# A change to a kernel

A Trainium2 kernel in raw Bass. Each change is traced through the code before it is run; then its result is given, and at the end why.

## The inputs

From the reference program:

~~~python
kernel_name = 'mk_adj_resnorm_d4_adj_128_6c685b'
~~~

The reference program's inputs, by name, type and shape:

~~~text
x: float32 [16, 1024, 128]
adj: float32 [16, 1024, 1024]
nodemask: int32 [16, 1024]
L0_gnn_U: float32 [128, 128]
L1_gnn_Wv: float32 [128, 128]
L1_gnn_bv: float32 [128]
L1_gnn_Wk: float32 [128, 128]
L1_gnn_bk: float32 [128]
L1_gnn_Wq: float32 [128, 128]
L1_gnn_bq: float32 [128]
L2_gnn_W: float32 [128, 128]
L2_gnn_a: float32 [4, 64]
L3_gnn_Wr1: float32 [128, 128]
L3_gnn_Wx1: float32 [128, 128]
L3_gnn_b1: float32 [128]
L3_gnn_g1: float32 [128]
L3_gnn_be1: float32 [128]
L3_gnn_Wr2: float32 [128, 128]
L3_gnn_Wx2: float32 [128, 128]
L3_gnn_b2: float32 [128]
L3_gnn_g2: float32 [128]
L3_gnn_be2: float32 [128]
L3_gnn_Wr3: float32 [128, 128]
L3_gnn_Wx3: float32 [128, 128]
L3_gnn_b3: float32 [128]
L3_gnn_g3: float32 [128]
L3_gnn_be3: float32 [128]
L3_gnn_Wl: float32 [384, 128]
L3_gnn_bl: float32 [128]
~~~

## The kernel

This version passes the check below. Parts that the changes do not touch are left out, as marked.

~~~python
from contextlib import ExitStack
import concourse.bass as bass
from concourse import mybir
G, N, D = 16, 1024, 128
P = 128
T = N // P
HALF = N // 2
HEADS = 4
# ... lines 9 to 14 stand in the diff
W32 = 32
CH = N // W32
QB = 2
GROUP = 4 * QB
# ... lines 19 to 29 stand in the diff
PLAN = (2, 1, 1, 1, 1, 1, 1, 2, 1, 1, 0, 2, 2, 2, 2)
PLAN_LATE = (0, 0, 0, 0, 0, 0, 0, 0, 0, 2, 2, 4, 4, 4, 4)
PLAN_LAST = PLAN[:9] + (3, 2, 2, 2)
TILES2 = HEADS * T
# ... lines 34 to 39 left out
def layers_0_to_2(nc, S):
    f32, bf16, f16 = mybir.dt.float32, mybir.dt.bfloat16, mybir.dt.float16
    u8, i32 = mybir.dt.uint8, mybir.dt.int32
    ALU, ACT, AX = mybir.AluOpType, mybir.ActivationFunctionType, mybir.AxisListType
# ... lines 44 to 50 stand in the diff
            return ctx.enter_context(nc.sbuf_tensor(name, shape, dt))
        def sem(name):
            return ctx.enter_context(nc.semaphore(name))
        bigI = sb("bigI", [P, P], bf16)
        ones0 = sb("ones0", [P, P], bf16)
        negbig = sb("negbig", [P, HALF], bf16)
        u0 = sb("u0", [P, D], f32)
        wt = sb("wt", [P, 4, D], f32)
        wext = sb("wext", [P, D + 2 * HEADS], f32)
# ... lines 60 to 76 stand in the diff
        agg = qT[:, :].rearrange("p (t c) -> p t c", t=T)
        vo = sb("vo", [P, T, D + 1], f32)
# ... lines 79 to 85 stand in the diff
        stats = sb("stats", [P, T, 6], f32)
        mv = sb("mv", [P, T, 2], f32)
        std = sb("std", [P, T], f32)
        shift = sb("shift", [P, T], f32)
        mx = sb("mx", [P, 2, T], f32)
        smax = sb("smax", [P, HEADS], f32)
        gmax = sb("gmax", [P, HEADS], f32)
        sc = sb("sc", [P, 3, T, HEADS], f32)
        ex = sb("ex", [P, 4, T, HEADS], f32)
        comb = sb("comb", [P, 2, T, 33], f32)
        M32 = sb("M32", [P, CH, QB, N // 4], i32)
        M = M32[:, :, :, :].rearrange("p s g c -> p (s g c)").bitcast(u8).rearrange("p (s g c) -> p s g c", s=CH, g=QB)
        mrow_i = sb("mrow_i", [P, QB, CH], i32)
        bias = sb("bias", [P, QB, CH], f32)
# ... lines 100 to 111 left out
        num, even_up, big, first, last, after = (small[:, i, :] for i in range(6))
# ... lines 113 to 124 left out
        ps = ctx.enter_context(nc.psum_tensor("ps", [P, SLOTS, N], f32))
        s_const = sem("const_ready")
        s_turn = sem("gpsimd_waited")
        s_w = sem("weights_loaded")
# ... lines 129 to 133 left out
        read = {k: sem(f"{k}_read") for k in counts(USES)}
# ... lines 135 to 142 left out
        s_xn = sem("xn_ready")
# ... lines 144 to 147 left out
        s_gmax = sem("src_max_everywhere")
        s_sc = sem("exponents_ready")
        s_ex = sem("exponentials_ready")
# ... lines 151 to 160 stand in the diff
        s_dil = sem("dilation_done")
        s_Mst = sem("dilation_stored")
        cn = counts(USES)
        def done(b, kind, i=0):
            return (b + (1 if kind in USES_START else -1 if kind == "x3t" else 0)) * cn[kind] + (i + 1)
        def norm(b, layer, last):
            return 3 * b + {1: 2, 0: 3, 2: 3 if last else 4}[layer]
        def half_of(b, par):
            return b * 8 + (16 - 8 * par)
        def nth(b, kind_count, i=0):
            return b * kind_count + (i + 1)
        block = ctx.enter_context(nc.Block())
        @block.sync
        def _(sp):
            for i, w in enumerate((Wv, Wk, Wq, W2)):
                sp.dma_start(wload[:, i, :], w).then_inc(s_w, 16)
            sp.dma_start(u0[:, :], U0).then_inc(s_w, 16)
# ... lines 178 to 184 stand in the diff
                                 a2[h, DH * e:DH * e + DH].rearrange("(d o) -> d o", o=1)).then_inc(s_w, 16)
            def load(b, par):
                sp.dma_start(xns[par][:, :, :], x[b].rearrange("(t p) d -> p t d", p=P)).then_inc(s_x[par], 16)
            def graph(b, par, last=False, more=True):
                sp.wait_ge(s_xn, norm(b, 2, last))
                sp.dma_start(x3_dram[b].rearrange("(t p) d -> p t d", p=P), xns[par][:, :, :]).then_inc(s_xnst, 16)
                sp.wait_ge(read["x3t"], nth(b, 1))
# ... lines 192 to 215 left out
            store_dilation(1)
            sp.wait_ge(s_Mst, 16 * G)
            sp.wait_ge(s_xnst, 16 * G)
# ... lines 219 to 229 stand in the diff
            GP.memset(eps_t[:, :], EPS)
# ... lines 231 to 237 stand in the diff
            for q in range(4):
                u = upper[32 * q:32 * q + 32, :, :]
                GP.affine_select(out=u, in_=u, compare_op=ALU.is_ge, fill=1.0, base=0,
                                 pattern=[[0, QB], [-1, W32]], channel_multiplier=1)
                gp.drain()
                u = lower[32 * q:32 * q + 32, :, :]
                GP.affine_select(out=u, in_=u, compare_op=ALU.is_ge, fill=1.0, base=0,
                                 pattern=[[0, QB], [1, W32]], channel_multiplier=-1)
                gp.drain()
            GP.tensor_copy(ident16[:, :], ident[:, :])
            GP.tensor_scalar(bigI[:, :], ident[:, :], BIG, None, ALU.mult)
            gp.drain().then_inc(s_const, 1)
            def wait(semaphore, value):
                gp.wait_ge(semaphore, value)
                gp.sem_inc(s_turn, 1)
            def load_adj(b, par, first_one=False):
                if not first_one:
                    gp.wait_ge(s_used, (b - 1) * TILES2)
                gp.dma_start(adjb[par][:, :, :], adj[b].rearrange("(t p) c -> p t c", p=P)).then_inc(s_adj[par], 16)
            def load_dilation(half):
                for q in range(4):
                    for g in range(QB):
                        b = GROUP * half + QB * q + g
                        gp.dma_start(M[32 * q:32 * q + 32, :, g, :],
                                     adj[b].rearrange("(s r) c -> r s c", r=W32)).then_inc(s_M, 16)
                        gp.dma_start(mrow_i[32 * q:32 * q + 32, g, :], mask_rows[b]).then_inc(s_M, 16)
            def graph(b, par, more=True, second_half=False):
                for i in range(T):
                    wait(read["s"], done(b, "s", i))
                    GP.tensor_scalar(pN[:, i % 2, :], pN[:, i % 2, :], 1.0, None, ALU.min)
                    gp.drain().then_inc(s_clamped, 1)
                if second_half:
                    wait(s_Mst, 16 * GROUP)
                    load_dilation(1)
                wait(s_smax, nth(b, 1))
# ... lines 273 to 280 stand in the diff
            load_adj(0, 0, True)
            load_adj(1, 1, True)
            load_dilation(0)
            with gp.Fori(0, G // 4) as pair:
# ... lines 285 to 288 left out
            with gp.Fori(1, G // 4 - 1) as pair:
                for par in range(2):
                    graph(pair * 2 + (GROUP + par), par)
            for par in range(2):
                graph(G - 2 + par, par, more=False)
# ... lines 294 to 300 stand in the diff
            pe.wait_ge(s_wtc, 1)
            PE.matmul(ps[:, 1, 0:2 * HEADS], wt[:, 3, :], ablk[:, :], start=True, stop=True).then_inc(s_wa, 1)
            pe.wait_ge(s_wac, 1)
            def ring(b, uses, before):
                at = [0]
                def slot():
                    n = at[0]
                    at[0] += 1
                    if n >= RING:
                        pe.wait_ge(read[uses[n - RING]], done(b, uses[n - RING], number(uses, n - RING)))
                    elif before == USES_START:
                        pe.wait_ge(read["agg"], 2)
                    elif before:
                        m = max(m for m in range(len(before)) if m % RING == n)
                        pe.wait_ge(read[before[m]], done(b - 1, before[m], number(before, m)))
                    return ps[:, n % RING, :]
                return slot
            def transposes(slot, kind, src):
                o = slot()
                for t in range(T):
                    ins = PE.transpose(o[:, P * t:P * t + P], src[:, t, :], ident[:, :])
                ins.then_inc(full[kind], 1)
            def x_times_u(b, par, slot):
# ... lines 324 to 326 left out
                pe.wait_ge(read["xt"], nth(b, 1))
                for t in range(T):
                    ins = PE.matmul(o[:, P * t:P * t + P], xTs[par][:, P * t:P * t + P], u0[:, :], start=True, stop=True)
                ins.then_inc(full["y"], 1)
            def aggregate(b, par, slot):
                pe.wait_ge(s_adj[par], half_of(b, par))
                pe.wait_ge(s_parts, nth(b, 3, 2))
                for i in range(T):
# ... lines 335 to 337 left out
                    for j in range(T):
                        w = adjb[par][:, j, P * i:P * i + P]
                        PE.matmul(o[:, r:r + 129], w, y3[:, 0, j, :], start=(j == 0), stop=False)
                        PE.matmul(o[:, r:r + 128], w, y3[:, 1, j, 0:D], start=False, stop=False)
                        ins = PE.matmul(o[:, r:r + 128], w, y3[:, 2, j, 0:D], start=False, stop=(j == T - 1))
                    if i % 4 == 3:
                        ins.then_inc(full["agg"], 1)
            def graph(b, par, before=USES, last=False):
                first = before == USES_START
                uses = uses_of(first, last)
                slot = ring(b, uses, before)
                xn, xT = xns[par], xTs[par]
                pe.wait_ge(s_xn, 1 if first else b * 3)
                transposes(slot, "x1t", xn)
                for kind, w in (("q", 2), ("k", 1)):
                    o = slot()
                    pe.wait_ge(read["x1t"], nth(b, 1))
                    for c in range(2):
                        ins = PE.matmul(o[:, HALF * c:HALF * c + HALF], wt[:, w, :], xT[:, HALF * c:HALF * c + HALF],
                                        start=True, stop=True)
                    ins.then_inc(full[kind], 1)
# ... lines 359 to 365 stand in the diff
                def scores(i):
                    o = slot()
                    for c in range(2):
                        cols = slice(HALF * c, HALF * c + HALF)
                        PE.matmul(o[:, cols], ones0[:, :], negbig[:, :], start=True, stop=False)
                        PE.matmul(o[:, cols], bigI[:, :], adjb[par][:, i, cols], start=False, stop=False)
                        ins = PE.matmul(o[:, cols], qT[:, P * i:P * i + P], kT[:, cols], start=False, stop=True)
# ... lines 373 to 381 stand in the diff
                    for j in range(T):
                        ins = PE.transpose(o[:, P * j:P * j + P], pN[:, i % 2, P * j:P * j + P], ident[:, :])
                    ins.then_inc(full["t"], 1)
# ... lines 385 to 387 left out
                    pe.wait_ge(read["t"], nth(b, T, i))
                    if i == 0:
                        pe.wait_ge(read["v"], nth(b, 1))
# ... lines 391 to 396 stand in the diff
                transposes(slot, "x2t", xn)
                for t in range(T):
                    if t % 4 == 0:
                        o = slot()
                    if t == 0:
                        pe.wait_ge(read["x2t"], nth(b, 1))
                    r = 256 * (t % 4)
                    ins = PE.matmul(o[:, r:r + D + 2 * HEADS], xT[:, P * t:P * t + P], wext[:, :], start=True, stop=True)
                    if t % 4 == 3:
                        ins.then_inc(full["wh"], 1)
                def dst_scores(h):
                    o = slot()
                    for c in range(2):
                        ins = PE.matmul(o[:, HALF * c:HALF * c + HALF], wab[:, h, :], xT[:, HALF * c:HALF * c + HALF],
                                        start=True, stop=True)
                    ins.then_inc(full["sj"], 1)
                def head(h):
                    o = ps[:, HEAD_SLOT, :]
                    if h > 0:
                        pe.wait_ge(s_phr, nth(b, HEADS, h - 1))
                    elif not first:
                        pe.wait_ge(s_phr, b * HEADS)
                    for i in range(T):
                        if i < TP:
                            pe.wait_ge(s_ind, nth(b, HEADS * TP, TP * h + i))
                        else:
# ... lines 423 to 447 stand in the diff
            start = ring(-1, USES_START, None)
            x_times_u(0, 0, start)
            aggregate(0, 0, start)
            graph(0, 0, before=USES_START)
            graph(1, 1, before=uses_of(first=True))
# ... lines 453 to 457 left out
            pe.wait_ge(s_xn, norm(G - 1, 2, True))
            transposes(lambda: ps[:, HEAD_SLOT, :], "x3t", xns[1])
        @block.scalar
        def _(act):
            act.wait_ge(s_wt, 1)
            A.copy(wt[:, :, :], ps[:, 0, 0:4 * P].rearrange("p (i d) -> p i d", i=4))
            A.copy(wext[:, 0:D], wload[:, 3, :])
            act.drain().then_inc(s_wtc, 1)
            act.wait_ge(s_wa, 1)
            A.copy(wext[:, D:D + 2 * HEADS], ps[:, 1, 0:2 * HEADS])
            act.drain()
            for h in range(HEADS):
                A.copy(wab[:, h, :], wext[:, D + HEADS + h:D + HEADS + h + 1].broadcast_to([P, P]))
            act.drain().then_inc(s_wac, 1)
            def ring(b, uses):
                at = [0]
                def slot(kind):
                    n = uses.index(kind, at[0])
                    at[0] = n + 1
                    act.wait_ge(full[kind], done(b, kind, number(uses, n)))
                    return ps[:, n % RING, :]
                return slot
            def deviation(count):
                act.wait_ge(s_var, count)
                A.activation(std[:, :], mv[:, :, 1], ACT.Sqrt, bias=eps_t[:, 0:1]).then_inc(s_std, 1)
            def normalise(count, xn):
# ... lines 484 to 486 left out
                act.drain().then_inc(s_xn, 1)
            def copy_xt(b, par, slot):
                if not isinstance(b, int) or b > 1:
                    act.wait_ge(s_hT, (b - 1) * 16)
                A.copy(xTs[par][:, :], slot("xt")).then_inc(read["xt"], 1)
            def y_first(slot):
                A.copy(y3[:, 0, :, 0:D], slot("y").rearrange("p (t d) -> p t d", t=T)).then_inc(s_parts, 1)
            def y_next(b, s):
                act.wait_ge(s_yrest, nth(b, 2, s - 1))
                A.copy(y3[:, s, :, 0:D], y_rest).then_inc(s_parts, 1)
            def relu_agg(b, slot):
                for c in range(2):
                    a = slot("agg").rearrange("p (t d) -> p t d", t=4)
                    act.wait_ge(s_aggd, nth(b, 2, c))
                    for t in range(4):
                        A.activation(agg[:, 4 * c + t, :], a[:, t, 0:D], ACT.Relu, scale=odn[:, 4 * c + t:4 * c + t + 1])
                    act.drain().then_inc(read["agg"], 1)
            def graph(b, par, first_one=False, last=False):
                uses = uses_of(first_one, last)
                slot = ring(b, uses)
                xn, xT = xns[par], xTs[par]
                A.copy(xT[:, :], slot("x1t")).then_inc(read["x1t"], 1)
                A.activation(qT[:, :], slot("q"), ACT.Relu, bias=bqk[:, 0:1]).then_inc(read["q"], 1)
                A.activation(kT[:, :], slot("k"), ACT.Relu, bias=bqk[:, 1:2]).then_inc(read["k"], 1)
                A.activation(vo[:, :, 0:D], slot("v").rearrange("p (t d) -> p t d", t=T), ACT.Relu).then_inc(read["v"], 1)
                uses_of_s = [n for n, kind in enumerate(uses) if kind == "s"]
                def exponentials(i):
                    if i >= 2:
                        act.wait_ge(full["t"], nth(b, T, i - 2))
                    act.wait_ge(s_nmx, nth(b, T, i))
                    A.activation(pN[:, i % 2, :], ps[:, uses_of_s[i] % RING, :], ACT.Exp, bias=mx[:, 1, i:i + 1])\
                        .then_inc(read["s"], 1)
                if not first_one:
                    deviation(norm(b - 1, 2, False))
                exponentials(0)
# ... lines 522 to 532 stand in the diff
                if not last:
                    copy_xt(b + 1, 1 - par, slot)
                deviation(norm(b, 1, last))
                if not last:
                    y_first(slot)
                normalise(norm(b, 1, last), xn)
                if not last:
                    y_next(b + 1, 1)
                A.copy(xT[:, :], slot("x2t")).then_inc(read["x2t"], 1)
                if not last:
                    y_next(b + 1, 2)
                for c in range(2):
# ... lines 545 to 568 stand in the diff
                            act.wait_ge(s_va, nth(b, 2, k))
                        else:
                            act.wait_ge(s_vb, nth(b, 4, 2 * (s - 1) + k))
                        A.copy(vs[:, :, s, two, :], va[:, :, two, :]).then_inc(s_vh, 1)
# ... lines 573 to 581 stand in the diff
                        normalise(norm(b, 0, last), xns[1 - par])
            start = ring(-1, USES_START)
            copy_xt(0, 0, start)
# ... lines 585 to 589 left out
            normalise(1, xns[0])
            graph(0, 0, first_one=True)
# ... lines 592 to 597 left out
            deviation(norm(G - 1, 2, True))
            normalise(norm(G - 1, 2, True), xns[1])
            act.wait_ge(full["x3t"], G)
            A.copy(xTs[1][:, :], ps[:, HEAD_SLOT, :]).then_inc(read["x3t"], 1)
        @block.vector
        def _(v):
# ... lines 604 to 723 left out
            def ring(b, uses):
                at = [0]
                def slot(kind):
                    n = uses.index(kind, at[0])
                    at[0] = n + 1
                    v.wait_ge(full[kind], done(b, kind, number(uses, n)))
                    return ps[:, n % RING, :]
# ... lines 731 to 745 left out
            def y_parts(b, slot):
# ... lines 747 to 749 left out
                V.tensor_tensor(y_rest, y, y3[:, 0, :, 0:D], ALU.subtract).then_inc(read["y"], 1)
# ... lines 751 to 757 left out
            def add_aggregate(b, xn):
                v.wait_ge(read["agg"], nth(b, 2, 1))
                V.tensor_tensor(xn[:, :, :], xn[:, :, :], agg, ALU.add)
            def graph(b, par, t0, plan=PLAN, first=False, last=False):
# ... lines 762 to 776 left out
                def row_max(i):
                    V.reduce_max(mx[:, 0, i:i + 1], slot("s"), AX.X)
                    v.drain()
                    V.tensor_scalar(mx[:, 1, i:i + 1], mx[:, 0, i:i + 1], CLAMP, -1.0, ALU.min, ALU.mult).then_inc(s_nmx, 1)
                uses_of_o = [n for n, kind in enumerate(uses) if kind == "o"]
                def add_attended(i):
                    v.wait_ge(full["o"], done(b, "o", i))
# ... lines 784 to 786 left out
                    V.scalar_tensor_tensor(xn[:, i, :], o[:, 0:D], cden[:, i:i + 1], xn[:, i, :], ALU.mult, ALU.add)\
                        .then_inc(read["o"], 1)
# ... lines 789 to 802 left out
                v.wait_ge(read["wh"], nth(b, cn["wh"], 1))
# ... lines 804 to 807 left out
                top = gmax[:, :].unsqueeze(1).broadcast_to([P, T, HEADS])
                V.tensor_tensor(sc[:, 0], wh[:, :, D:D + HEADS], top, ALU.subtract)
                V.tensor_tensor(sc[:, 2], wh[:, :, D + HEADS:D + 2 * HEADS], top, ALU.add)
# ... lines 811 to 816 left out
                whh = wh[:, :, 0:D].rearrange("p t (h c) -> p t h c", h=HEADS)
                for two in HALVES:
                    for e in range(2):
                        V.tensor_tensor(va[:, :, two, 33 * e:33 * e + DH], whh[:, :, two, :],
                                        ex[:, e, :, two].unsqueeze(3).broadcast_to([P, T, HEADS // 2, DH]), ALU.mult)
                        V.tensor_copy(va[:, :, two, 33 * e + DH], ex[:, e, :, two])
                    v.drain().then_inc(s_va, 1)
                for s in range(2):
                    for k, two in enumerate(HALVES):
                        v.wait_ge(s_vh, nth(b, 6, 2 * s + k))
                        V.tensor_tensor(va[:, :, two, :], va[:, :, two, :], vs[:, :, s, two, :], ALU.subtract)
# ... lines 828 to 843 stand in the diff
                    v.drain()
                    V.reciprocal(cden[:, :], comb[:, 0, :, DH])
                    v.drain()
                    V.tensor_tensor(comb[:, 0, :, 0:DH], comb[:, 0, :, 0:DH],
                                    cden[:, :].unsqueeze(2).broadcast_to([P, T, DH]), ALU.mult)
                    v.drain()
                    V.tensor_tensor(xn[:, :, DH * h:DH * h + DH], xn[:, :, DH * h:DH * h + DH], comb[:, 0, :, 0:DH], ALU.add)
# ... lines 851 to 854 left out
                for h in range(HEADS):
                    mask(h)
                    if h == 1 and not last:
                        add_aggregate(b + 1, xns[1 - par])
                        moments(xns[1 - par])
                    fill()
                    combine(h)
                    if h == 1 and not last:
                        scale_and_shift(norm(b, 0, last))
# ... lines 864 to 866 left out
            def start_half(half):
                v.wait_ge(s_M, 32 * GROUP * (half + 1))
                V.tensor_scalar(bias[:, :, :], mrow_i[:, :, :], 0.0, -1.0e5, ALU.is_equal, ALU.mult)
                v.drain()
# ... lines 871 to 876 stand in the diff
                degrees(start, c)
            add_aggregate(0, xns[0])
            moments(xns[0])
            scale_and_shift(1)
            start_half(0)
            graph(0, 0, 0, first=True)
# ... lines 883 to 894 left out
            scale_and_shift(norm(G - 1, 2, True))
            v.drain().then_inc(s_dil, 1)
def layer_3(nc, S):
    f32, bf16, u8, i32 = mybir.dt.float32, mybir.dt.bfloat16, mybir.dt.uint8, mybir.dt.int32
# ... lines 899 to 905 stand in the diff
        def sb(name, shape, dt):
            return ctx.enter_context(nc.sbuf_tensor(name, shape, dt))
        def sem(name):
            return ctx.enter_context(nc.semaphore(name))
# ... lines 910 to 919 left out
        ad = [sb(f"ad{i}", [P, T, N], bf16) for i in range(2)]
        adt = [sb(f"adt{i}", [P, T, N], bf16) for i in range(2)]
        hin = [sb(f"hin{i}", [P, L, N], f32) for i in range(2)]
        hout = [sb(f"hout{i}", [P, N], f32) for i in range(2)]
        rest = sb("rest3", [P, T, D], f32)
# ... lines 925 to 931 stand in the diff
        shift = sb("shift3", [P, T], f32)
        rden = sb("rden3", [P, T], f32)
        ss = sb("ss", [P, T], f32)
# ... lines 935 to 943 left out
        ps = ctx.enter_context(nc.psum_tensor("ps3", [P, 4 * N], f32))
        GROUPS = 3
        RT_AT = 7 * HALF
        def agg_at(i):
            return HALF * (4 + i // 3) + (D + 1) * (i % 3)
        def yz(c):
            return ps[:, N * c:N * c + N].rearrange("p (t d) -> p t d", t=4)
# ... lines 951 to 957 left out
        s_w = sem("sage_weights_loaded")
# ... lines 959 to 984 left out
        def nth(g, count, i=0):
            return g * count + (i + 1)
# ... lines 987 to 1002 left out
        def adt_tiles(eng, copy, b, par, start, which, done):
# ... lines 1004 to 1006 left out
            for j in range(which, T, 2):
                eng.wait_ge(full["adt"], nth(b, T, j))
                copy(adt[par][:, j, :], ps[:, N * which:N * which + N]).then_inc(done, 1)
        block = ctx.enter_context(nc.Block())
        @block.sync
        def _(sp):
            sp.dma_start(mask_i[:, :, :], mask_tiles).then_inc(s_w, 16)
            for l, (Wr, Wx, b, g, be) in enumerate(blocks):
                sp.dma_start(wrx[:, l, 0:D], Wr).then_inc(s_w, 16)
                sp.dma_start(wrx[:, l, D:2 * D], Wx).then_inc(s_w, 16)
                sp.dma_start(wl[:, l, :], Wl[D * l:D * l + D, :]).then_inc(s_w, 16)
                sp.dma_start(gb[:, l, 0:1], g.rearrange("(d o) -> d o", o=1)).then_inc(s_w, 16)
                sp.dma_start(gb[:, l, 1:2], be.rearrange("(d o) -> d o", o=1)).then_inc(s_w, 16)
            sp.wait_ge(S.zeroed, 1)
            for l, (Wr, Wx, b, g, be) in enumerate(blocks):
                sp.dma_start(brow[0:1, l, D:2 * D], b.rearrange("(o d) -> o d", o=1)).then_inc(s_w, 16)
            sp.dma_start(brow[0:1, L, 0:D], bl.rearrange("(o d) -> o d", o=1)).then_inc(s_w, 16)
            for l in range(L):
                def store(b, par, peeled):
                    g = b + l * G
                    if l == 0:
                        sp.wait_ge(s_adt_a, nth(g, T // 2, T // 2 - 1))
                        sp.wait_ge(s_adt_v, nth(g, T // 2, T // 2 - 1))
                        sp.dma_start(S.adt_dram[b], adt[par][:, :, :]).then_inc(s_adts[par], 16)
                    sp.wait_ge(read_rt, nth(g, 2, 1))
                    sp.dma_start(S.h_dram[l + 1, b], hout[par][:, :]).then_inc(s_hs[par], 16)
                each_graph(sp, store)
            def final(b, par, peeled):
# ... lines 1035 to 1040 left out
                for l in range(L):
                    sp.dma_start(hin[par][:, l, :], S.h_dram[l + 1, b]).then_inc(s_pin[par], 16)
                sp.dma_start(x3[par][:, :, :], S.x3_dram[b].rearrange("(t p) d -> p t d", p=P)).then_inc(s_pin[par], 16)
                if not peeled:
                    final_store(b - 2, par)
            def final_store(b, par):
                sp.wait_ge(s_out, nth(b, 1))
                sp.dma_start(S.out[b].rearrange("(t p) d -> p t d", p=P), xo[par][:, :, :]).then_inc(s_st[par], 16)
            each_graph(sp, final)
            for par in range(2):
                final_store(G - 2 + par, par)
            for par in range(2):
                sp.wait_ge(s_st[par], 8 * G)
# ... lines 1054 to 1064 stand in the diff
                if l > 0:
                    gp.wait_ge(s_hs[par], even(g - G, par))
                if l > 0 or not peeled:
                    gp.wait_ge(full["yz"], (g - 1) * 2)
                gp.dma_start(hin[par][:, 0, :], S.h_dram[l, b]).then_inc(s_hin[par], 16)
            def graph(b, par, peeled):
                load_h(0, b, par, peeled)
                if not peeled:
                    gp.wait_ge(full["adt"], (b - 1) * T)
                gp.dma_start(ad[par][:, :, :], S.dilated[b].rearrange("(t p) c -> p t c", p=P)).then_inc(s_ad[par], 16)
            each_graph(gp, graph)
            for l in range(1, L):
                def later(b, par, peeled):
                    load_h(l, b, par, peeled)
                    gp.wait_ge(full["agg"], (b + (l * G - 1)) * GROUPS)
                    gp.dma_start(adt[par][:, :, :], S.adt_dram[b]).then_inc(s_adt[par], 16)
                if l == 1:
                    for par in range(2):
                        gp.wait_ge(s_adts[par], 8 * G)
                each_graph(gp, later)
        @block.tensor
        def _(pe):
            pe.wait_ge(s_w, 16 * (1 + 5 * L + L + 1))
            pe.wait_ge(S.zeroed, 1)
            PE.matmul(ps[:, 0:2 * D], row0[:, :], brow[:, 0, :], start=True, stop=True).then_inc(s_crow, 1)
            pe.wait_ge(s_crowc, 1)
            for l in range(L):
                def transform(b, par, start):
                    g = b + l * G
                    if l == 0:
                        pe.wait_ge(s_ad[par], even(b, par))
                        for j in range(T):
# ... lines 1097 to 1101 left out
                            for i in range(T):
                                ins = PE.matmul(ps[:, (j % 2) * N + P * i:(j % 2) * N + P * i + P],
                                                ad[par][:, i, P * j:P * j + P], ident16[:, :], start=True, stop=True)
                            ins.then_inc(full["adt"], 1)
                    pe.wait_ge(s_hin[par], even(g, par))
                    w = wrx[:, 0, :] if l == 0 else wrx_s[:, :]
                    for c in range(2):
# ... lines 1109 to 1113 left out
                        for t in range(4 * c, 4 * c + 4):
                            o = ps[:, 2 * D * t:2 * D * t + 2 * D]
                            PE.matmul(o, hin[par][:, 0, P * t:P * t + P], w, start=True, stop=False)
                            ins = PE.matmul(o, ones3[:, :], crow3[:, :], start=False, stop=True)
                        ins.then_inc(full["yz"], 1)
                def transpose_half(b, par, half):
# ... lines 1120 to 1125 left out
                    for t in range(4):
                        ins = PE.transpose(ps[:, RT_AT + P * t:RT_AT + P * t + P], z[par][:, 4 * half + t, :], ident[:, :])
                    ins.then_inc(full["rt"], 1)
                def aggregate(b, par, tiles, start):
                    g = b + l * G
                    for i in tiles:
# ... lines 1132 to 1141 left out
                        for j in range(T):
# ... lines 1143 to 1145 left out
                            ins = PE.matmul(ps[:, r:r + 128], wj, y3[par][:, 2, j, 0:D], start=False, stop=(j == T - 1))
                        if i % 3 == 2 or i == T - 1:
                            ins.then_inc(full["agg"], 1)
# ... lines 1149 to 1160 left out
                if l < L - 1:
                    PE.matmul(ps[:, 0:2 * D], betas[:, l, :], wrx[:, l + 1, :], start=True, stop=False)
                    PE.matmul(ps[:, 0:2 * D], row0[:, :], brow[:, l + 1, :], start=False, stop=True).then_inc(s_crow, 1)
                else:
                    for m in range(L):
                        PE.matmul(ps[:, 0:D], betas[:, m, :], wl[:, m, :], start=(m == 0), stop=(m == L - 1))
                    PE.matmul(ps[:, N:N + D], row0[:, :], brow[:, L, 0:D], start=True, stop=True).then_inc(s_crow, 1)
                pe.wait_ge(s_crowc, l + 2)
            def final(b, par, peeled):
# ... lines 1170 to 1172 left out
                for t in range(T):
# ... lines 1174 to 1176 left out
                    ins = PE.matmul(o, ones3[:, :], crow3[:, 0:D], start=False, stop=True)
                ins.then_inc(s_pp, 1)
            each_graph(pe, final)
        @block.scalar
        def _(act):
            for l in range(L):
                def rounded(b, par, start):
# ... lines 1184 to 1188 left out
                    for c in range(2):
                        act.wait_ge(full["yz"], nth(g, 2, c))
                        A.copy(y3[par][:, 0, 4 * c:4 * c + 4, 0:D], yz(c)[:, :, 0:D]).then_inc(s_y0, 1)
                def other_parts(b, par):
                    g = b + l * G
                    act.wait_ge(s_rest, nth(g, 2, 0))
                    A.copy(y3[par][:, 1, :, 0:D], rest[:, :, :]).then_inc(s_y1, 1)
                    act.wait_ge(s_rest, nth(g, 2, 1))
                    A.copy(y3[par][:, 2, :, 0:D], rest[:, :, :]).then_inc(s_y2, 1)
                def evacuated(b, par):
                    g = b + l * G
                    for c in range(2):
                        act.wait_ge(read_yz_v, nth(g, 2, c))
                        A.copy(z[par][:, 4 * c:4 * c + 4, :], yz(c)[:, :, D:2 * D]).then_inc(read_yz_a, 1)
# ... lines 1203 to 1236 left out
                A.activation(bn[:, 3:4], bn[:, 2:3], ACT.Sqrt, bias=eps_t[:, 0:1]).then_inc(s_bns, 1)
            def final(b, par, peeled):
                act.wait_ge(s_var, nth(b, 1))
                A.activation(std[:, :], mv[:, :, 1], ACT.Sqrt, bias=eps_t[:, 0:1]).then_inc(s_std, 1)
                act.wait_ge(s_shift, nth(b, 1))
                for t in range(T):
                    A.activation(xo[par][:, t, :], xo[par][:, t, :], ACT.Identity, bias=shift[:, t:t + 1],
                                 scale=rden[:, t:t + 1])
# ... lines 1245 to 1247 left out
        def _(v):
            for par in range(2):
                V.memset(y3[par][:, 0, :, D:D + 1], 1.0)
            v.wait_ge(s_w, 16 * (1 + 5 * L + L + 1))
# ... lines 1252 to 1262 left out
            v.wait_ge(S.zeroed, 1)
            crow_parts(2 * D, 1)
            v.sem_inc(s_crowc, 1)
            for l in range(L):
                def remainders(b, par, start):
# ... lines 1268 to 1272 left out
                    for c in range(2):
                        v.wait_ge(s_y0, nth(g, 2, c))
                        V.tensor_tensor(rest[:, 4 * c:4 * c + 4, :], yz(c)[:, :, 0:D], y3[par][:, 0, 4 * c:4 * c + 4, 0:D],
                                        ALU.subtract).then_inc(read_yz_v, 1)
# ... lines 1277 to 1280 left out
                def graph(b, par, start=False, last=False):
# ... lines 1282 to 1285 left out
                    for k in range(GROUPS):
                        tiles = range(3 * k, min(3 * k + 3, T))
# ... lines 1288 to 1338 left out
            def final(b, par, peeled):
# ... lines 1340 to 1350 left out
                for t in range(T):
                    V.scalar_tensor_tensor(xf[:, t, :], xf[:, t, :], mcol[:, t:t + 1], x3[par][:, t, :], ALU.mult, ALU.add)
# ... lines 1353 to 1364 left out
                V.scalar_tensor_tensor(shift[:, :], mv[:, :, 0], -1.0, rden[:, :], ALU.mult, ALU.mult)
                v.drain().then_inc(s_shift, 1)
            each_graph(v, final)
def build(nc, S):
    f32, bf16, u8 = mybir.dt.float32, mybir.dt.bfloat16, mybir.dt.uint8
    S.dilated = nc.dram_tensor("dilated", [G, N, N], u8, kind="Internal").ap()
    S.adt_dram = nc.dram_tensor("adt_dram", [G, P, T, N], bf16, kind="Internal").ap()
# ... lines 1372 to 1377 stand in the diff
        S.eps_t = ctx.enter_context(nc.sbuf_tensor("eps_t", [P, 1], f32))
        S.zeroed = ctx.enter_context(nc.semaphore("bias_rows_zeroed"))
        layers_0_to_2(nc, S)
        layer_3(nc, S)
# ... lines 1382 to 1385 left out
def kernel(**inputs):
# ... lines 1387 to 1403 left out
    S = SimpleNamespace(out=out)
    S.inputs_0_to_2 = [ap[n] for n in ["x", "adj", "mask_rows"] + _NAMES[3:12]]
    S.inputs_3 = (ap["mask_tiles"], [[ap[f"L3_gnn_{w}{l}"] for w in ("Wr", "Wx", "b", "g", "be")] for l in (1, 2, 3)],
                  ap["L3_gnn_Wl"], ap["L3_gnn_bl"])
# ... lines 1408 to 1410 left out
~~~

## The check

Each version is built for the chip and then run in the instruction-level simulator with its race detector on. The run must end, and the outputs must be finite and agree with the reference within bounds. A version can fail by a data race, a semaphore race, a deadlock, NaN or inf, wrong values, a read of memory that it has not written, or a refusal by the build. The simulator fills memory that was never written with NaN and refuses most reads of bytes that still belong to an earlier tile.

## Change 1, to the kernel above

~~~diff
--- before.py
+++ after.py
@@ -9,6 +9,7 @@
 DH = D // HEADS
 HALVES = (slice(0, HEADS // 2), slice(HEADS // 2, HEADS))
 EPS = 1e-5
+STEEP = 1e20
 BIG = 9.0e15
 CLAMP = 9.0e13
 SLOPE = 0.2
@@ -19,11 +20,13 @@
 MAGIC = 8388608.0
 USES_START = ["xt", "y", "agg", "agg"]
 def uses_of(first=False, last=False):
-    u = ["x1t", "q", "k", "v", "s", "s"] + ([] if first else ["x3t"])
+    u = ["x1t", "q", "k", "v", "s", "s"]
     for i in range(T):
         u += ["t"] + (["s"] if i + 2 < T else []) + ["o"]
+        if i == 0 and not first:
+            u += ["x3t"]
     u += ([] if last else ["xt", "y"]) + ["x2t", "wh", "wh", "sj"] + ([] if last else ["agg", "agg"])
-    return u + ["qa", "sj", "qa", "sj", "qa", "sj", "qa"]
+    return u + ["qa", "sj", "sj", "qa", "sj"]
 USES = uses_of()
 RING = 3
 HEAD_SLOT = 3
@@ -44,7 +47,7 @@
     V, A, PE, GP = nc.vector, nc.scalar, nc.tensor, nc.gpsimd
     x, adj, mask_rows, U0, Wv, bv, Wk, bk, Wq, bq, W2, a2 = S.inputs_0_to_2
     dilated, x3_dram, h_dram = S.dilated, S.x3_dram, S.h_dram
-    ident, ident16, row0, eps_t = S.ident, S.ident16, S.row0, S.eps_t
+    ident, ident16, row0, ones3, eps_t = S.ident, S.ident16, S.row0, S.ones3, S.eps_t
     ctx = ExitStack()
     with ctx:
         def sb(name, shape, dt):
@@ -60,17 +63,19 @@
         ablk = sb("ablk", [P, 2 * HEADS], f32)
         wab = sb("wab", [P, HEADS, P], f32)
         bqk = sb("bqk", [P, 2], f32)
-        bvrow = sb("bvrow", [P, D], f32)
+        bv3 = sb("bv3", [P, D], bf16)
         adjb = [sb(f"adj{i}", [P, T, N], bf16) for i in range(2)]
         xns = [sb(f"xn{i}", [P, T, D], f32) for i in range(2)]
         xTs = [sb(f"xT{i}", [P, N], f32) for i in range(2)]
         pN = sb("pN", [P, 2, N], f32)
         wload = pN[:, 0, 0:4 * D].rearrange("p (i d) -> p i d", i=4)
-        pT_qa = sb("pT_qa", [P, HEADS * T * 66], f32)
+        pT_qa = sb("pT_qa", [P, 2 * T * P], f32)
         pT = pT_qa[:, 0:2 * N].rearrange("p (i j c) -> p i j c", i=2, j=T)
-        qa = pT_qa[:, :].rearrange("p (h t c) -> p h t c", h=HEADS, t=T)
+        qa = pT_qa[:, 0:T * HEADS * 33].rearrange("p (two t h c) -> p two t h c", two=2, t=T, h=HEADS // 2)
         qT = sb("qT", [P, N], f32)
         kT = sb("kT", [P, N], f32)
+        bvrow = kT[:, 0:D]
+        bv16 = qT[:, :].bitcast(bf16)[:, 0:3 * D].rearrange("p (s d) -> p s d", s=3)
         y3 = pN[:, :, :].rearrange("p i c -> p (i c)").bitcast(bf16)[:, 0:3 * T * (D + 1)]\
             .rearrange("p (s t c) -> p s t c", s=3, t=T)
         y_rest = kT[:, :].rearrange("p (t c) -> p t c", t=T)
@@ -79,7 +84,8 @@
         vs = sb("vs", [P, T, 3, HEADS, 66], bf16)
         va = sb("va", [P, T, HEADS, 66], f32)
         wh = sb("wh", [P, T, D + 2 * HEADS], f32)
-        sgn = sb("sgn", [P, T, N], bf16)
+        step = sb("step", [P, T, N], bf16)
+        steep = sb("steep", [P, T, HEADS], f32)
         rden = sb("rden", [P, T], f32)
         odn = sb("odn", [P, T], f32)
         cden = sb("cden", [P, T], f32)
@@ -151,10 +157,10 @@
         s_va = sem("values_weighted")
         s_vb = sem("value_rest_ready")
         s_vh = sem("value_part_rounded")
-        s_sgn = sem("sign_ready")
+        s_step = sem("step_ready")
         s_ind = sem("masked_by_gpsimd")
         s_indv = sem("masked_by_vector")
-        s_used = sem("sign_used")
+        s_used = sem("step_used")
         s_phr = sem("head_read")
         s_hT = sem("x3t_stored")
         s_M = sem("dilation_loaded")
@@ -178,7 +184,8 @@
             sp.dma_start(bqk[:, 0:1], bq.rearrange("(d o) -> d o", o=1)).then_inc(s_w, 16)
             sp.dma_start(bqk[:, 1:2], bk.rearrange("(d o) -> d o", o=1)).then_inc(s_w, 16)
             sp.wait_ge(s_const, 1)
-            sp.dma_start(bvrow[0:1, :], bv.rearrange("(o d) -> o d", o=1)).then_inc(s_w, 16)
+            for s in range(3):
+                sp.dma_start(bvrow[32 * s:32 * s + 1, :], bv.rearrange("(o d) -> o d", o=1)).then_inc(s_w, 16)
             for h in range(HEADS):
                 for e in range(2):
                     sp.dma_start(ablk[DH * h:DH * h + DH, HEADS * e + h:HEADS * e + h + 1],
@@ -219,11 +226,13 @@
             sp.wait_ge(s_hT, 16 * G)
         @block.gpsimd
         def _(gp):
-            GP.memset(bvrow[:, :], 0.0)
+            GP.memset(bvrow, 0.0)
             GP.memset(ablk[:, :], 0.0)
             GP.memset(ident[:, :], 0.0)
             GP.memset(row0[:, :], 0.0)
             GP.memset(ones0[:, :], 0.0)
+            GP.memset(ones3[:, :], 0.0)
+            GP.memset(bv3[:, :], 0.0)
             GP.memset(negbig[:, :], 0.0)
             GP.memset(upper[:, :, :], 0.0)
             GP.memset(lower[:, :, :], 0.0)
@@ -231,7 +240,10 @@
             gp.drain()
             GP.memset(row0[0:1, :], 1.0)
             GP.memset(ones0[0:1, :], 1.0)
+            for s in range(3):
+                GP.memset(ones3[32 * s:32 * s + 1, :], 1.0)
             GP.memset(negbig[0:1, :], -BIG)
+            gp.drain()
             GP.affine_select(out=ident[:, :], in_=ident[:, :], compare_op=ALU.not_equal, fill=1.0,
                              base=0, pattern=[[-1, P]], channel_multiplier=1)
             gp.drain()
@@ -273,8 +285,8 @@
                 GP.partition_all_reduce(gmax[:, :], smax[:, :], P, bass.bass_isa.ReduceOp.max).then_inc(s_gmax, 1)
                 for h in range(HEADS):
                     for i in range(TP):
-                        wait(s_sgn, nth(b, TILES2, T * h + i))
-                        GP.tensor_tensor(sgn[:, i, :], sgn[:, i, :], adjb[par][:, i, :], ALU.mult)
+                        wait(s_step, nth(b, TILES2, T * h + i))
+                        GP.tensor_tensor(step[:, i, :], step[:, i, :], adjb[par][:, i, :], ALU.mult)
                         gp.drain().then_inc(s_ind, 1)
                 if more:
                     load_adj(b + 2, par)
@@ -294,7 +306,7 @@
         @block.tensor
         def _(pe):
             pe.wait_ge(s_const, 1)
-            pe.wait_ge(s_w, 16 * 16)
+            pe.wait_ge(s_w, 16 * 18)
             for i in range(4):
                 PE.transpose(ps[:, 0, P * i:P * i + P], wload[:, i, :], ident[:, :])
             pe.drain().then_inc(s_wt, 1)
@@ -359,7 +371,7 @@
                 o = slot()
                 for t in range(T):
                     PE.matmul(o[:, P * t:P * t + P], xT[:, P * t:P * t + P], wt[:, 0, :], start=True, stop=False)
-                    ins = PE.matmul(o[:, P * t:P * t + P], row0[:, :], bvrow[:, :], start=False, stop=True)
+                    ins = PE.matmul(o[:, P * t:P * t + P], ones3[:, :], bv3[:, :], start=False, stop=True)
                 ins.then_inc(full["v"], 1)
                 pe.wait_ge(read["q"], nth(b, 1))
                 pe.wait_ge(read["k"], nth(b, 1))
@@ -373,9 +385,6 @@
                     ins.then_inc(full["s"], 1)
                 scores(0)
                 scores(1)
-                if not first:
-                    pe.wait_ge(s_xn, norm(b - 1, 2, False))
-                    transposes(slot, "x3t", xns[1 - par])
                 for i in range(T):
                     o = slot()
                     pe.wait_ge(s_clamped, nth(b, T, i))
@@ -391,6 +400,9 @@
                     for j in range(T):
                         ins = PE.matmul(o[:, 0:D + 1], pT[:, i % 2, j, :], vo[:, j, :], start=(j == 0), stop=(j == T - 1))
                     ins.then_inc(full["o"], 1)
+                    if i == 0 and not first:
+                        pe.wait_ge(s_xn, norm(b - 1, 2, False))
+                        transposes(slot, "x3t", xns[1 - par])
                 if not last:
                     x_times_u(b + 1, 1 - par, slot)
                 pe.wait_ge(s_xn, norm(b, 1, last))
@@ -423,25 +435,26 @@
                             pe.wait_ge(s_indv, nth(b, HEADS * (T - TP), (T - TP) * h + i - TP))
                         for j in range(T):
                             for s in range(3):
-                                ins = PE.matmul(o[:, P * j:P * j + 66], sgn[:, i, P * j:P * j + P], vs[:, i, s, h, :],
+                                ins = PE.matmul(o[:, P * j:P * j + 66], step[:, i, P * j:P * j + P], vs[:, i, s, h, :],
                                                 start=(i == 0 and s == 0 and j % 4 == 0),
                                                 stop=(i == T - 1 and s == 2 and j % 4 == 3))
                         ins.then_inc(s_used, 1)
-                def neighbours(h):
+                def neighbours(k):
                     o = slot()
-                    if h % 2 == 0:
-                        pe.wait_ge(s_vh, nth(b, 6, 4 + h // 2))
+                    pe.wait_ge(s_vh, nth(b, 6, 4 + k))
                     for j in range(T):
                         for i in range(T):
                             for s in range(3):
-                                ins = PE.matmul(o[:, P * j:P * j + 66], adjb[par][:, i, P * j:P * j + P], vs[:, i, s, h, :],
+                                ins = PE.matmul(o[:, P * j:P * j + 66].rearrange("p (h c) -> p h c", h=2),
+                                                adjb[par][:, i, P * j:P * j + P], vs[:, i, s, HALVES[k], 33:66],
                                                 start=(i == 0 and s == 0), stop=(i == T - 1 and s == 2))
                     ins.then_inc(full["qa"], 1)
                 dst_scores(0)
                 if not last:
                     aggregate(b + 1, 1 - par, slot)
                 for h in range(HEADS):
-                    neighbours(h)
+                    if h % 2 == 0:
+                        neighbours(h // 2)
                     if h + 1 < HEADS:
                         dst_scores(h + 1)
                     head(h)
@@ -522,11 +535,11 @@
                 if not first_one:
                     normalise(norm(b - 1, 2, False), xns[1 - par])
                 for i in range(T):
-                    if i == 0 and not first_one:
+                    if i + 1 < T:
+                        exponentials(i + 1)
+                    if i == 1 and not first_one:
                         act.wait_ge(full["x3t"], done(b, "x3t"))
                         A.copy(xTs[1 - par][:, :], ps[:, uses.index("x3t") % RING, :]).then_inc(read["x3t"], 1)
-                    if i + 1 < T:
-                        exponentials(i + 1)
                     if i >= 2:
                         act.wait_ge(full["o"], nth(b, T, i - 2))
                     A.copy(pT[:, i % 2, :, :], slot("t").rearrange("p (j i) -> p j i", j=T)).then_inc(read["t"], 1)
@@ -545,24 +558,26 @@
                     A.copy(wh[:, 4 * c:4 * c + 4, :],
                            slot("wh").rearrange("p (t d) -> p t d", t=4)[:, :, 0:D + 2 * HEADS]).then_inc(read["wh"], 1)
                 act.drain()
-                def signs(h, o, tiles):
+                A.activation(steep[:, :, :], wh[:, :, D:D + HEADS], ACT.Copy, scale=STEEP)
+                act.drain()
+                def steps(h, o, tiles):
                     for i in tiles:
                         if h > 0:
                             act.wait_ge(s_used, nth(b, TILES2, T * (h - 1) + i))
                         elif not first_one:
                             act.wait_ge(s_used, b * TILES2)
-                        A.activation(sgn[:, i, :], o, ACT.Sign, bias=wh[:, i, D + h:D + h + 1]).then_inc(s_sgn, 1)
+                        A.activation(step[:, i, :], o, ACT.Sigmoid, bias=steep[:, i, h:h + 1], scale=STEEP).then_inc(s_step, 1)
                     if T - 1 in tiles:
                         act.drain().then_inc(read["sj"], 1)
                 o = slot("sj")
-                signs(0, o, range(T // 2))
+                steps(0, o, range(T // 2))
                 act.wait_ge(s_sc, nth(b, 1))
                 A.activation(ex[:, 0], sc[:, 0], ACT.Exp)
                 A.activation(ex[:, 1], sc[:, 0], ACT.Exp, scale=SLOPE)
                 A.activation(ex[:, 2], sc[:, 1], ACT.Exp, scale=1.0 - SLOPE)
                 A.activation(ex[:, 3], sc[:, 2], ACT.Exp, scale=SLOPE - 1.0)
                 act.drain().then_inc(s_ex, 1)
-                signs(0, o, range(T // 2, T))
+                steps(0, o, range(T // 2, T))
                 for s in range(3):
                     for k, two in enumerate(HALVES):
                         if s == 0:
@@ -573,9 +588,11 @@
                 if not last:
                     relu_agg(b + 1, slot)
                 for h in range(HEADS):
-                    A.copy(qa[:, h, :, :], slot("qa").rearrange("p (t d) -> p t d", t=T)[:, :, 0:66]).then_inc(read["qa"], 1)
+                    if h % 2 == 0:
+                        A.copy(qa[:, h // 2].rearrange("p t h c -> p t (h c)"),
+                               slot("qa").rearrange("p (t d) -> p t d", t=T)[:, :, 0:66]).then_inc(read["qa"], 1)
                     if h + 1 < HEADS:
-                        signs(h + 1, slot("sj"), range(T))
+                        steps(h + 1, slot("sj"), range(T))
                     if h == 1 and not last:
                         deviation(norm(b, 0, last))
                     if h == 2 and not last:
@@ -828,16 +845,15 @@
                         v.drain().then_inc(s_vb, 1)
                 def mask(h):
                     for i in range(TP, T):
-                        v.wait_ge(s_sgn, nth(b, TILES2, T * h + i))
-                        V.tensor_tensor(sgn[:, i, :], sgn[:, i, :], adjb[par][:, i, :], ALU.mult).then_inc(s_indv, 1)
+                        v.wait_ge(s_step, nth(b, TILES2, T * h + i))
+                        V.tensor_tensor(step[:, i, :], step[:, i, :], adjb[par][:, i, :], ALU.mult).then_inc(s_indv, 1)
                 def combine(h):
                     v.wait_ge(s_used, nth(b, TILES2, T * h + T - 1))
                     o = ps[:, HEAD_SLOT, :].rearrange("p (t d) -> p t d", t=T)
-                    v.wait_ge(read["qa"], done(b, "qa", h))
-                    V.tensor_tensor(comb[:, 1], qa[:, h, :, 33:66], o[:, :, 33:66], ALU.subtract)
-                    V.tensor_tensor(comb[:, 0], qa[:, h, :, 0:33], o[:, :, 0:33], ALU.add)
+                    v.wait_ge(read["qa"], done(b, "qa", h // 2))
+                    V.tensor_tensor(comb[:, 1], qa[:, h // 2, :, h % 2, :], o[:, :, 33:66], ALU.subtract)
+                    V.tensor_tensor(comb[:, 0], o[:, :, 0:33], ex[:, 2, :, h].unsqueeze(2).broadcast_to([P, T, 33]), ALU.mult)
                     v.drain().then_inc(s_phr, 1)
-                    V.tensor_tensor(comb[:, 0], comb[:, 0], ex[:, 2, :, h].unsqueeze(2).broadcast_to([P, T, 33]), ALU.mult)
                     V.tensor_tensor(comb[:, 1], comb[:, 1], ex[:, 3, :, h].unsqueeze(2).broadcast_to([P, T, 33]), ALU.mult)
                     v.drain()
                     V.tensor_tensor(comb[:, 0], comb[:, 0], comb[:, 1], ALU.add)
@@ -871,6 +887,13 @@
                 V.tensor_scalar(bias[:, :, :], bias[:, :, :], 0.5, None, ALU.add)
                 v.drain()
             V.memset(vo[:, :, D:D + 1], 1.0)
+            v.wait_ge(s_w, 16 * 18)
+            for s in range(3):
+                V.tensor_copy(bv16[:, s, :], bvrow)
+                v.drain()
+                V.tensor_copy(bv3[32 * s:32 * s + 1, :], bv16[32 * s:32 * s + 1, s, :])
+                V.tensor_tensor(bvrow, bvrow, bv16[:, s, :], ALU.subtract)
+                v.drain()
             start = ring(-1, USES_START)
             y_parts(0, start)
             for c in range(2):
@@ -899,7 +922,7 @@
     ALU, ACT, AX = mybir.AluOpType, mybir.ActivationFunctionType, mybir.AxisListType
     V, A, PE, GP = nc.vector, nc.scalar, nc.tensor, nc.gpsimd
     mask_tiles, blocks, Wl, bl = S.inputs_3
-    ident, ident16, row0, eps_t = S.ident, S.ident16, S.row0, S.eps_t
+    ident, ident16, row0, ones3, eps_t = S.ident, S.ident16, S.row0, S.ones3, S.eps_t
     L = len(blocks)
     ctx = ExitStack()
     with ctx:
@@ -925,7 +948,6 @@
         z = [sb(f"z{i}", [P, T, D], f32) for i in range(2)]
         junk = sb("junk", [P, N], f32)
         y3 = [sb(f"y3{i}", [P, 3, T, D + 1], bf16) for i in range(2)]
-        ones3 = sb("ones3", [P, P], bf16)
         crow3 = sb("crow3", [P, 2 * D], bf16)
         crow16 = sb("crow16", [P, 3, 2 * D], bf16)
         mcol = sb("mcol", [P, T], f32)
@@ -1054,11 +1076,7 @@
         @block.gpsimd
         def _(gp):
             GP.memset(brow[:, :, :], 0.0)
-            GP.memset(ones3[:, :], 0.0)
             GP.memset(crow3[:, :], 0.0)
-            gp.drain()
-            for s in range(3):
-                GP.memset(ones3[32 * s:32 * s + 1, :], 1.0)
             gp.drain().then_inc(S.zeroed, 1)
             def load_h(l, b, par, peeled):
                 g = b + l * G
@@ -1372,6 +1390,7 @@
     S.x3_dram = nc.dram_tensor("x3_dram", [G, N, D], f32, kind="Internal").ap()
     S.h_dram = nc.dram_tensor("h_dram", [4, G, D, N], f32, kind="Internal").ap()
     with ExitStack() as ctx:
+        S.ones3 = ctx.enter_context(nc.sbuf_tensor("ones3", [P, P], bf16))
         S.ident = ctx.enter_context(nc.sbuf_tensor("ident", [P, P], f32))
         S.ident16 = ctx.enter_context(nc.sbuf_tensor("ident16", [P, P], bf16))
         S.row0 = ctx.enter_context(nc.sbuf_tensor("row0", [P, P], f32))
~~~

### Trace

1. Hunks in order.
 - Constants: `STEEP = 1e20`.
 - `uses_of`: x3t moves after the first o; tail becomes `qa sj sj qa sj`.
 - Buffers: `bvrow` aliases `kT`, `bv16` aliases `qT`, new `bv3`; `pT_qa` shrinks and `qa` is re-laid; `sgn` becomes `step`, plus `steep`.
 - Semaphores s_sgn/s_used are renamed.
 - Sync: three bias-row DMAs. GpSimd: memsets for ones3 and bv3, a drain, step mask.
 - PE: s_w 16*18, bias matmul, x3t moved, head uses step, `neighbours(k)` per half.
 - ACT: x3t copy at i == 1, `steep`, Sigmoid, two qa copies.
 - Vector: mask, combine, bias split.
 - Layer 3: ones3 comes from S; its allocation and memsets go.

2. Ring length. A middle graph is: 0-5 x1t q k v s s; 6 t, 7 s, 8 o, 9 x3t; then 10 t, 11 s, 12 o, and so on to 24; 25 t, 26 o, 27 t, 28 o; 29 xt, 30 y, 31 x2t, 32-33 wh, 34 sj, 35-36 agg, 37 qa, 38 sj, 39 sj, 40 qa, 41 sj. That is 42 uses. First has 41, last 38. The next graph takes slots 0..2 by `max(m ... if m % RING == n)` over `before`, so any length works.

3. Does PE call slots in that order? h=0: neighbours(0), dst_scores(1). h=1: dst_scores(2). h=2: neighbours(1), dst_scores(3). h=3: none. This gives qa sj sj qa sj. ACT takes qa, sj at h=0, sj at h=1, qa, sj at h=2: equal. `cn["qa"]` is 2, and combine waits `done(b, "qa", h // 2)`: for b=1, values 3,3,4,4.

4. Can the head ring deadlock? qa37 needs sj34 read, which ACT posts after steps(0) without needing a head of this graph. sj38 and sj39 need agg35 and agg36, read in relu_agg before the head loop. qa40 needs qa37, copied at h=0. sj41 needs sj38, read by steps(1), which waits on head(0)'s s_used; PE ran head(0) earlier. steps(2) waits on head(1), steps(3) on head(2); PE reaches head(2) after sj41 is issued, and that slot depends only on steps(1). No cycle.

5. Moved x3t. Slot 9 needs t6 read, already waited for before o(0). It waits for s_xn of b-1, posted by `normalise(norm(b - 1, 2, False), ...)` before ACT's loop. ACT at i=0 runs exponentials(1) and copies pT(0); at i=1 exponentials(2), then waits for x3t. exponentials(2) needs s7, issued before x3t on PE, and full t(0). PE's t10 needs s7 read, which exponentials(2) gives before the x3t wait. o12 needs x3t9 read, given before ACT takes t(1). ACT and PE do not cross.

6. New edge: s11 is scores(3), now needing `read["o"]` of o8, from Vector's add_attended(0). Formerly x3t was 6 and s11 needed s8, scores(2). If Vector ran row_max(3) before add_attended(0), it would wait for full s(3) for ever. The order of these two calls stands in lines 789-802, left out, so it stays open. With row_max(i+2) and add_attended(i) in one trip it is safe. Later ones: s14 needs s11, s17 needs s14, so only this one trip is exposed.

7. x3t buffers. sp stores and reloads `xns` only after `read["x3t"]`; the next xt is at 29, well after. The xTs[1-par] copy keeps its semaphore, and copy_xt still waits for s_hT.

8. Bias rows. The count on s_w: 4 weights + 1 U0 + 2 biases + 3 bv + 8 ablk = 18. Both waits are 16*18, full totals, so partial DMA completions cannot satisfy them. bvrow is zeroed by GpSimd before s_const, and sp waits for s_const. Vector reads after s_w 288.

9. Aliases. bvrow is kT columns 0..127, bv16 is 384 bf16 = 768 bytes of qT. The next writer of kT is Vector's y_rest, after its own drain. qT's next writer is relu_agg on ACT, behind s_aggd from Vector, whose `degrees` come later. Each remainder step drains between copy and subtract, and bv3 rows at partitions 0, 32, 64 match bv16's partitions, so both SBUF operands start in legal, equal quadrants. PE reads bv3 in graph 0's v, after s_parts; ACT's third part waits for s_yrest, posted by Vector after the split. Other bv3 rows are memset by GpSimd before s_const.

10. ones3: full memset, `gp.drain()`, rows set to 1, another drain, then s_const, which PE waits for. ones3 rows times bv3 rows sum three parts, reproducing bv. Both operands are bf16. Layer 3's PE comes later in the same queue, and S.zeroed still covers crow3 and brow after a drain.

11. qa space: 2*8*2*33 = 1056 of 2048 floats; pT takes exactly 2048. ACT writes qa after full qa, which PE posts after the last o matmul, so pT readers are done. The next graph's pT write follows s_nmx from Vector, in its program after combine(3). The merged write `(h c)` is 66 contiguous elements.

12. neighbours(k): out [P,2,33] in columns P*j..P*j+65, rhs `vs[:, i, s, HALVES[k], 33:66]` [P,2,33]. Each j finishes before the next start clears its bank's bits, so no open partial sum is lost. s_vh index 4+k is the third part of that half; heads 0,1 and 2,3 follow it.

13. Arithmetic. Before: qa0 + o0 = 2·Σstep·v0, and qa1 - o1 = 2·Σ(1-step)·v1. Now o0 = Σstep·v0, and qa1 - o1 = Σ(1-step)·v1; the common 2 cancels in `reciprocal(cden)`. In exact arithmetic a tie gives sigmoid 0.5, matching sign 0. Both PSUM sums take i and s in the same order, so an all-ones step cancels as before.

14. Sigmoid: scale 1e20 and bias up to about 1e21 stay finite in fp32; saturation gives 0 or 1. steep is written after `act.drain()` on wh and drained before steps, and earlier readers are on ACT itself. Its bias operand is [P,1] fp32, legal.

15. combine: s_phr comes after a drain following both PSUM reads, each with one PSUM input. comb[:,0] is now scaled in that first read, and comb[:,1] is scaled after the drain. The add follows another drain.

16. Space in layers 0 to 2: -512 (bvrow) +256 (bv3) +256 (ones3) -256 (pT_qa) +128 (steep) = -128 bytes. Layer 3 is unchanged.

17. Weighing: no printed line shows a fault. The riskiest new access is the bias split through kT and qT, closed by `v.wait_ge(s_w, 16 * 18)` and the drains. The residual doubt is step 6, a hang resting on left-out Vector order. A pass is expected.

Verdict before the run: it passes the check (chance of passing: 80 in 100).

### Result

The version passed the check.

## Why change 1 passed

A near version failed with a data race:

~~~text
RaceCondition: Serialization hazard (Pool instruction with Q7 core 0 writing SBUF partitions 32-47 then Pool instruction with Q7 core 2 writing SBUF partitions 32-47): the earlier instruction is Pool instruction #19 and engine Pool is only synchronized with Pool instructions through #15 when the current instruction issues; two Q7 cores both reading, or both writing, the same 16 SBUF partitions at the same time can corrupt data and hang the Pool engine (seen on trn2 hardware). Make the Pool engine wait for the earlier instruction's completion before it issues the current one.
Earlier instruction:
[cut]
~~~

From that version to this one:

~~~diff
--- before.py
+++ after.py
@@ -244,4 +244,5 @@
                 GP.memset(ones3[32 * s:32 * s + 1, :], 1.0)
             GP.memset(negbig[0:1, :], -BIG)
+            gp.drain()
             GP.affine_select(out=ident[:, :], in_=ident[:, :], compare_op=ALU.not_equal, fill=1.0,
                              base=0, pattern=[[-1, P]], channel_multiplier=1)
~~~

The easiest break is on the Pool queue. The change adds `GP.memset(ones3[32 * s:32 * s + 1, :], 1.0)`. Q7 cores are counted from the operand's start partition, so at s = 1 core 0 owns partitions 32-47. The full-height `affine_select` on `ident` starts at 0, so there core 2 owns 32-47. The added `gp.drain()` after `GP.memset(negbig[0:1, :], -BIG)` makes the first finish before the second issues.

The near version lacks only that drain. Its message names core 0, then core 2, both writing 32-47, with Pool synchronized only through #15 when the earlier one is #19. #19 fits the s = 1 memset: of the printed Pool writes in that stretch only it puts core 0 on 32-47, and it is the fourth after the earlier `gp.drain()`, which fits #15. The later one fits the `affine_select`, the first full-height write after it. The buffers differ: the message's rule is about two cores on the same 16 partitions, not shared bytes. The Trainium skill's GPSIMD page ("GPSIMD Engine Reference") supports the background: consecutive Pool instructions are no barrier between cores.

Before this change the row memsets there (`row0`, `ones0`, `negbig`) all began at partition 0, so core 0 kept its own partitions. The old `ones3` rows stood in layer 3, followed by `gp.drain().then_inc(S.zeroed, 1)`. The full memset of `ones3` is likewise separated from its rows by the earlier `gp.drain()`.

On a chip. No chip run of this version is shown, and a pass in the simulator leaves that open.

The trace in hindsight. The forecast was right. Step 7 is false in one part: `sp` issues the `x3_dram` store of `xns` after `s_xn` and before its wait on `read["x3t"]`; that store only reads `xns`, so the slip does not bear on the result. Step 10 comes nearest to the cause: it cites "another drain" but uses it only for `ones3` reaching PE before `s_const`, and never maps Q7 cores for starts 32 and 64 against `ident`. Step 17 therefore names the bias split as the riskiest access, whose closing lines hold but which is not where the near version broke. Recounted and correct: 42, 41 and 38 uses, the 18 DMAs (288), 1056 of 2048 floats, and -128 bytes. Step 6 rested on left-out Vector order; the pass settles that hang doubt in the simulator. Step 9 leans on left-out `s_yrest` and `s_aggd` lines, and step 14's 1e21 bias is a guess. No second fault was asserted.

To carry over. When a Pool instruction on a slice starting at partition 32 or 64 is added, map its Q7 cores from that start and check for a drain before a neighbouring Pool instruction with another start touches the same 16 partitions, even in a different buffer.
